# A change to a kernel

A Trainium2 kernel in Tile for eight cores. Each change is traced through the code before it is run; then its result is given, and at the end why.

## The inputs

From the reference program:

~~~python
kernel_name = 'mk_xattn_ffn_d1_seqx_r4_635667'
~~~

The reference program's inputs, by name, type and shape, before any split over the cores:

~~~text
x: bfloat16 [2, 1024, 256]
ctx_1024: bfloat16 [2, 64, 256]
L0_xattn_Wq: bfloat16 [256, 256]
L0_xattn_bq: bfloat16 [256]
L0_xattn_Wk: bfloat16 [256, 256]
L0_xattn_bk: bfloat16 [256]
L0_xattn_Wv: bfloat16 [256, 256]
L0_xattn_bv: bfloat16 [256]
L0_ffn_Wq: bfloat16 [256, 512]
L0_ffn_Wkv: bfloat16 [256, 1024]
L0_ffn_Ws: bfloat16 [256, 8]
L0_ffn_Wo: bfloat16 [8, 64, 256]
L0_ffn_bo: bfloat16 [8, 256]
~~~

## The kernel

This version passes the check below.

~~~python
import numpy as np
import concourse.bass as bass
from concourse import mybir
from concourse.libnrt import PhysicalAddress
from concourse.masks import make_identity
from concourse.replica_groups import (
    get_dma_mask_from_physical,
    logical_to_physical_core_id,
)
AF = mybir.ActivationFunctionType
ALU = mybir.AluOpType
AX = mybir.AxisListType
BF = mybir.dt.bfloat16
F32 = mybir.dt.float32
POOL = mybir.EngineType.Pool
SP = mybir.EngineType.SP
EPS = 1e-5
LOW, HIGH = 1e-25, 1e30
BRANCHING = [mybir.EngineType.PE, mybir.EngineType.Activation, mybir.EngineType.DVE]
SUMS = 8 * 128
CHIP = [list(range(8))]
PAIRS = 4
KV = 256 + 260
def input_shard_spec():
    return {
        "x": ("core_a", ("core_b", "hbm"), None),
        "ctx_1024": ("core_a", None, None),
    }
def _place(arm):
    rank = arm.logical % 8
    base = arm.logical - rank
    return rank, [logical_to_physical_core_id(base + q, arm.node_id_4) for q in range(8)]
class _InOrder:
    def __init__(self, tc, engine):
        self._tc, self._engine = tc, engine
    def __getattr__(self, name):
        call = getattr(self._engine, name)
        return lambda *a, **k: self._tc.keep_in_program_order(call(*a, **k))
def kernel(tc, ins, outs):
    nc = tc.nc
    pe, act, dve, pool = (_InOrder(tc, e) for e in (nc.tensor, nc.scalar, nc.vector, nc.gpsimd))
    out = outs[0]
    with (
        tc.sbuf_pool(name="const", bufs=1) as cp,
        tc.sbuf_pool(name="pt", bufs=3) as ptp,
        tc.psum_pool(name="ps", bufs=1) as pp,
    ):
        def sb(shape, name, dt=BF):
            return cp.tile(shape, dt, name=name)
        ctx = sb([64, 256], "ctx")
        x_sb = sb([128, 2, 256], "x_sb")
        wq = sb([128, 2, 256], "wq")
        wk = sb([128, 2, 256], "wk")
        wv = sb([128, 2, 256], "wv")
        bq = sb([128, 2], "bq")
        bv = sb([1, 256], "bv")
        wqf = sb([128, 2, 512], "wqf")
        wkvf = sb([128, 2, 1024], "wkvf")
        ws = sb([128, 2, 8], "ws")
        wo = sb([128, 4, 256], "wo")
        bo = sb([8, 256], "bo")
        for dst, src in (
            (wk, ins["L0_xattn_Wk"][:, :].rearrange("(k p) c -> p k c", p=128)),
            (ctx, ins["ctx_1024"][0]),
            (wq, ins["L0_xattn_Wq"][:, :].rearrange("(k p) c -> p k c", p=128)),
            (x_sb, ins["x"][0].rearrange("(p j) c -> p j c", j=2)),
            (wv, ins["L0_xattn_Wv"][:, :].rearrange("(k p) c -> p k c", p=128)),
            (bq, ins["L0_xattn_bq"][:].rearrange("(k p) -> p k", p=128)),
            (bv, ins["L0_xattn_bv"][:].unsqueeze(0)),
            (wkvf, ins["L0_ffn_Wkv"][:, :].rearrange("(k p) d -> p k d", p=128)),
            (wqf, ins["L0_ffn_Wq"][:, :].rearrange("(k p) d -> p k d", p=128)),
            (ws, ins["L0_ffn_Ws"][:, :].rearrange("(k p) h -> p k h", p=128)),
            (wo, ins["L0_ffn_Wo"][:, :, :].flatten().rearrange("(g p e) -> p g e", p=128, e=256)),
            (bo, ins["L0_ffn_bo"][:, :]),
        ):
            nc.sync.dma_start(out=dst[:], in_=src)
        nhalf = sb([128, 2], "nhalf", F32)
        dve.memset(nhalf[:], -0.5)
        warm = sb([128, 1], "warm")
        act.activation(warm[:], nhalf[:, 0:1], AF.Exp)
        ones = sb([128, 128], "ones")
        dve.memset(ones[:], 1.0)
        ident = sb([128, 128], "ident")
        make_identity(nc, ident[:])
        qz = [sb([128, PAIRS, 2, 128], f"qz{j}") for j in range(2)]
        for j in range(2):
            dve.memset(qz[j][:], 0.0)
        kvo = [sb([128, 2, KV], f"kvo{j}") for j in range(2)]
        kvr = [[sb([128, 3, KV], f"kvr{j}{g}") for g in range(2)] for j in range(2)]
        for j in range(2):
            pool.memset(kvo[j][:, :, 256:].rearrange("p g (b e) -> p g b e", e=65)[:, :, :, 64:65], 1.0)
        every = [sb([128, 8, 256], f"every{j}") for j in range(2)]
        identf = sb([128, 128], "identf", F32)
        pool.tensor_copy(identf[:], ident[:])
        def ps_s(shape, name, dt=F32):
            return pp.tile(shape, dt, name=name, tag="s", bufs=2)
        def ps_a(i, shape, name, dt=F32):
            return pp.tile(shape, dt, name=name, tag=f"a{i}")
        def ptr(out_ap, in_ap, n=128):
            pe.transpose(out_ap, in_ap, ident[:n, :n])
        def keep_warm(dump, n):
            for _ in range(n):
                pe.matmul(dump, ones[:], ones[:], start=True, stop=True, skip_group_check=True)
        kc_ps = ps_a(3, [128, 512], "kc_ps")
        keep_warm(kc_ps[:, 384:512], 18)
        wkT = sb([128, 2, 256], "wkT")
        wkT_ps = [ps_a(c, [128, 256], f"wkT_ps{c}", BF) for c in range(2)]
        for c in range(2):
            for k in range(2):
                ptr(wkT_ps[c][:, k * 128:(k + 1) * 128], wk[:, k, c * 128:(c + 1) * 128])
        ctxT_ps = ps_a(2, [128, 2, 64], "ctxT_ps", BF)
        for c in range(2):
            ptr(ctxT_ps[:, c], ctx[:, c * 128:(c + 1) * 128], 64)
        act.copy(wkT[:, 0], wkT_ps[0][:])
        dve.tensor_copy(wkT[:, 1], wkT_ps[1][:])
        ctxT = sb([128, 2, 64], "ctxT")
        dve.tensor_copy(ctxT[:], ctxT_ps[:])
        keep_warm(kc_ps[:, 384:512], 4)
        wqm = sb([128, 2], "wqm", F32)
        wqmb = sb([128, 2, 2], "wqmb")
        junk = sb([128, 256], "junk")
        for k in range(2):
            act.activation(junk[:], wq[:, k], AF.Copy, scale=-1.0 / 256, accum_out=wqm[:, k:k + 1])
        kcv = kc_ps[:, 0:128].rearrange("p (m s) -> p m s", m=2)
        for m in range(2):
            for k in range(2):
                pe.matmul(kcv[:, m], wkT[:, k, m * 128:(m + 1) * 128], ctxT[:, k], start=(k == 0), stop=(k == 1))
        kc = sb([128, 2, 2, 64], "kc")
        dve.tensor_copy(kc[:, 0], kcv)
        dve.tensor_tensor(kc[:, 1], kcv, kc[:, 0], op=ALU.subtract)
        pool.tensor_copy(wqmb[:, 0], wqm[:])
        pool.tensor_tensor(wqmb[:, 1], wqm[:], wqmb[:, 0], op=ALU.subtract)
        xT_ps = ps_s([128, 2, 256], "xT_ps", BF)
        for j in range(2):
            for c in range(2):
                ptr(xT_ps[:, c, j * 128:(j + 1) * 128], x_sb[:, j, c * 128:(c + 1) * 128])
        xT = sb([128, 2, 256], "xT")
        act.copy(xT[:], xT_ps[:])
        wvT_ps = ps_s([128, 2, 256], "wvT_ps", BF)
        for k in range(2):
            for c in range(2):
                ptr(wvT_ps[:, c, k * 128:(k + 1) * 128], wv[:, k, c * 128:(c + 1) * 128])
        wvT = sb([128, 2, 256], "wvT")
        act.copy(wvT[:], wvT_ps[:])
        st = [sb([128, 6], f"st{i}", F32) for i in range(4)]
        mv = sb([128, 4, 2], "mv", F32)
        rst = [sb([128, n], f"rs{i}", F32) for i, n in enumerate((2, 1, 1))]
        rs = [rst[0][:, 0:1], rst[0][:, 1:2], rst[1][:], rst[2][:]]
        def inverse_std(t, i, n):
            pool.tensor_scalar(t, mv[:, i:i + n, 1], EPS, None, op0=ALU.add)
            pool.tensor_tensor(t, t, nhalf[:, 0:n], op=ALU.pow)
        for j in range(2):
            dve.bn_stats(st[j][:], x_sb[:, j])
        for j in range(2):
            dve.bn_aggr(mv[:, j], st[j][:])
        inverse_std(rst[0][:], 0, 2)
        m_ps = ps_a(0, [128, 2, 64], "m_ps")
        for half in range(2):
            for m in range(2):
                for k in range(2):
                    pe.matmul(m_ps[:, m], wq[:, k, m * 128:(m + 1) * 128], kc[:, half, k], start=(half + m + k == 0), stop=False, skip_group_check=True)
        for a, b in ((0, 0), (1, 0), (0, 1)):
            for k in range(2):
                for m in range(2):
                    pe.matmul(m_ps[:, m], wqmb[:, a, k:k + 1].to_broadcast([128, 128]), kc[:, b, k], start=False, stop=(b + k == 2), skip_group_check=True)
        bqk_ps = ps_a(1, [128, 64], "bqk_ps")
        for half in range(2):
            for k in range(2):
                pe.matmul(bqk_ps[:], bq[:, k:k + 1].to_broadcast([128, 128]), kc[:, half, k], start=(half + k == 0), stop=(half + k == 2))
        m_sb = sb([128, 2, 2, 64], "m_sb")
        dve.tensor_copy(m_sb[:, 0], m_ps[:])
        dve.tensor_tensor(m_sb[:, 1], m_ps[:], m_sb[:, 0], op=ALU.subtract)
        bqk = sb([128, 64], "bqk", F32)
        act.copy(bqk[:], bqk_ps[:])
        vc_ps = ps_a(2, [128, 512], "vc_ps")
        for k in range(2):
            pe.matmul(vc_ps[:64, 0:256], ctxT[:, k], wvT[:, k], start=(k == 0), stop=False)
        pe.matmul(vc_ps[:64, 0:256], ones[0:1, 0:64], bv[:], start=False, stop=True)
        vc = sb([64, 2, 256], "vc")
        act.copy(vc[:, 0], vc_ps[:64, 0:256])
        t1 = sb([128, 2, 64], "t1", F32)
        nmax = sb([128, 2], "nmax", F32)
        pc = sb([128, 2, 64], "pc")
        pcs = sb([128, 2], "pcs", F32)
        pcr = sb([128, 2], "pcr", F32)
        pcT = sb([64, 2, 128], "pcT")
        x1 = sb([128, 2, 256], "x1", F32)
        h2 = sb([128, 2, 256], "h2")
        h2T = [sb([128, 2, 128], f"h2T{j}") for j in range(2)]
        mu2 = [mv[:, 2 + j, 0:1] for j in range(2)]
        for j in range(2):
            sc_ps = ps_a(3 - 3 * j, [128, 64], f"sc_ps{j}")
            for half in range(2):
                for k in range(2):
                    pe.matmul(sc_ps[:], xT[:, k, j * 128:(j + 1) * 128], m_sb[:, half, k], start=(half + k == 0), stop=(half + k == 2))
            dve.scalar_tensor_tensor(t1[:, j], sc_ps[:], rs[j], bqk[:], op0=ALU.mult, op1=ALU.add)
            dve.tensor_reduce(nmax[:, j:j + 1], t1[:, j], axis=AX.X, op=ALU.max, negate=True)
            act.activation(pc[:, j], t1[:, j], AF.Exp, bias=nmax[:, j:j + 1], accum_out=pcs[:, j:j + 1])
        dve.tensor_tensor(vc[:, 1], vc_ps[:64, 0:256], vc[:, 0], op=ALU.subtract)
        dump = ps_a(1, [128, 512], "dump")
        wsm_ps = dump[:, 128:136]
        for k in range(2):
            pe.matmul(wsm_ps, ones[:], ws[:, k], start=(k == 0), stop=(k == 1))
        wsf = sb([128, 2, 8], "wsf", F32)
        keep_warm(dump[:, 384:512], 8)
        pcT_ps = [dump[0:64, 0:64].bitcast(BF), ps_s([64, 128], "pcT_ps1", BF)[:]]
        for j in range(2):
            ptr(pcT_ps[j], pc[:, j])
        dve.tensor_copy(pcT[:, 0], pcT_ps[0])
        act.copy(pcT[:, 1], pcT_ps[1])
        for j in range(2):
            dve.reciprocal(pcr[:, j:j + 1], pcs[:, j:j + 1])
        dve.scalar_tensor_tensor(wsf[:], wsm_ps.unsqueeze(1).to_broadcast([128, 2, 8]), -1.0 / 256, ws[:], op0=ALU.mult, op1=ALU.add)
        av_ps = [ps_a(2 + j, [128, 256], f"av_ps{j}") for j in range(2)]
        for j in range(2):
            for half in range(2):
                pe.matmul(av_ps[j][:], pcT[:, j], vc[:, half], start=(half == 0), stop=(half == 1))
        keep_warm(dump[:, 384:512], 6)
        x1T = sb([128, 2, 2, 128], "x1T", F32)
        x1T_ps = [ps_a(0, [128, 2, 128], "x1T_ps0"), ps_s([128, 2, 128], "x1T_ps1")]
        for j in range(2):
            dve.scalar_tensor_tensor(x1[:, j], av_ps[j][:], pcr[:, j:j + 1], x_sb[:, j], op0=ALU.mult, op1=ALU.add)
            dve.bn_stats(st[2 + j][:], x1[:, j])
            dve.bn_aggr(mv[:, 2 + j], st[2 + j][:])
            inverse_std(rst[1 + j][:], 2 + j, 1)
            for c in range(2):
                pe.transpose(x1T_ps[j][:, c], x1[:, j, c * 128:(c + 1) * 128], identf[:])
            act.copy(x1T[:, j], x1T_ps[j][:])
            if j == 0:
                keep_warm(dump[:, 384:512], 7)
        def normalize(j):
            dve.tensor_scalar(h2[:, j], x1[:, j], mu2[j], rs[2 + j], op0=ALU.subtract, op1=ALU.mult)
        def turn_h2(j):
            h2T_ps = ps_s([128, 2, 128], f"h2T_ps{j}", BF) if j else ps_a(1, [128, 2, 128], f"h2T_ps{j}", BF)
            for c in range(2):
                ptr(h2T_ps[:, c], h2[:, j, c * 128:(c + 1) * 128])
            (dve.tensor_copy if j else act.copy)(h2T[j][:], h2T_ps[:])
        z = sb([128, 2, 8], "z", F32)
        z_ps = ps_a(2, [128, 2, 8], "z_ps")
        def logits(j):
            for k in range(2):
                pe.matmul(z_ps[:, j], x1T[:, j, k], wsf[:, k], start=(k == 0), stop=(k == 1))
        def project_k(j):
            k_ps = ps_a(3 - j, [128, PAIRS, 128], f"k_ps{j}")
            for p in range(PAIRS):
                for k in range(2):
                    pe.matmul(k_ps[:, p], wkvf[:, k, p * 128:(p + 1) * 128], h2T[j][:, k], start=(k == 0), stop=(k == 1))
            (dve.tensor_copy if j else act.copy)(
                kvo[j][:, :, 0:256].rearrange("p g (i n) -> p g i n", i=2), k_ps[:].rearrange("p (g i) n -> p g i n", g=2)
            )
        def project_v(j):
            v_ps = ps_a(0, [128, 512], "v_ps1") if j else ps_s([128, 512], "v_ps0")
            for k in range(2):
                pe.matmul(v_ps[:], h2T[j][:, k], wkvf[:, k, 512:1024], start=(k == 0), stop=(k == 1))
            (dve.tensor_copy if j else act.copy)(
                kvo[j][:, :, 256:].rearrange("p g (b e) -> p g b e", e=65)[:, :, :, 0:64],
                v_ps[:].rearrange("p (g b e) -> p g b e", g=2, e=64),
            )
        def project_q(j, q_ps, pairs):
            for i, p in enumerate(pairs):
                for k in range(2):
                    pe.matmul(q_ps[:, i], wqf[:, k, p * 128:(p + 1) * 128], h2T[j][:, k], start=(k == 0), stop=(k == 1))
        def pad_q(copy, j, q_ps, pairs, heads=range(2)):
            for h in heads:
                copy(qz[j][h * 64:(h + 1) * 64, pairs[0]:pairs[-1] + 1, h], q_ps[h * 64:(h + 1) * 64])
        normalize(0)
        logits(0)
        turn_h2(0)
        logits(1)
        normalize(1)
        for j in range(2):
            dve.tensor_scalar(z[:, j], z_ps[:, j], rs[2 + j], None, op0=ALU.mult)
        project_k(0)
        turn_h2(1)
        project_v(0)
        q0a = ps_a(0, [128, 2, 128], "q0a")
        project_q(0, q0a, (0, 1))
        pad_q(dve.tensor_copy, 0, q0a, (0, 1))
        q0b = ps_a(1, [128, 2, 128], "q0b")
        project_q(0, q0b, (2, 3))
        pad_q(act.copy, 0, q0b, (2, 3))
        project_k(1)
        units = []
        def own(t, j, pairs):
            units.extend((p, kvo[t][:, p // 2], j) for p in pairs)
        def remote(t, j, pairs):
            units.extend((p, kvr[t][p // 2][:, x], j) for p in pairs for x in range(3))
        own(0, 0, range(PAIRS))
        own(1, 0, range(PAIRS))
        own(0, 1, range(3))
        own(1, 1, range(3))
        remote(0, 0, range(PAIRS))
        remote(0, 1, range(2))
        remote(1, 0, range(PAIRS))
        remote(0, 1, (2,))
        remote(1, 1, range(3))
        own(0, 1, (3,))
        own(1, 1, (3,))
        remote(0, 1, (3,))
        remote(1, 1, (3,))
        last = {(u[0], u[2]): i for i, u in enumerate(units)}
        groups = [range(i, i + 4) for i in range(0, len(units), 4)]
        s_of, e_of = {}, {}
        def scores(i):
            s = s_of[i] = ps_s([128, 4, 2, 128], "s")
            for n, u in enumerate(groups[i]):
                p, src, j = units[u]
                pe.matmul(s[:, n], src[:, p % 2 * 128:(p % 2 + 1) * 128], qz[j][:, p], start=True, stop=True)
        def exps(i):
            e = e_of[i] = ptp.tile([128, 4, 2, 128], BF, name="e")
            act.activation(e[:], s_of.pop(i)[:], AF.Exp, scale=0.125)
        acc = [None] * 3
        opened = set()
        def acc_of(p, j):
            return acc[j][:, p] if p < 3 else acc[2][:, j]
        def values(i):
            e = e_of.pop(i)
            for n, u in enumerate(groups[i]):
                p, src, j = units[u]
                va = src[:, 256 + p % 2 * 130:256 + (p % 2 + 1) * 130].rearrange("p (h e) -> p h e", h=2)
                bank = j if p < 3 else 2
                for h in range(2):
                    pe.matmul(acc_of(p, j)[:, h], e[:, n, h], va[:, h], start=bank not in opened, stop=(u == last[p, j]), skip_group_check=True)
                    opened.add(bank)
        hs = sb([128, 2, 8], "hs", F32)
        hsb = sb([128, 2, 8], "hsb")
        hsT = sb([8, 2, 128], "hsT")
        ez = sb([128, 2, 8], "ez", F32)
        def head_scores():
            sg = sb([128, 2, 8], "sg", F32)
            dve.tensor_scalar(ez[:], ez[:], 1.0, None, op0=ALU.add)
            dve.reciprocal(sg[:], ez[:])
            top = sb([128, 2, 8], "top", F32)
            rest = sb([128, 2, 8], "rest", F32)
            for j in range(2):
                dve.max(top[:, j], sg[:, j])
            dve.memset(top[:, :, 3:8], 2.0)
            for j in range(2):
                dve.match_replace(out=rest[:, j], in_to_replace=top[:, j], in_values=sg[:, j], imm_value=-1.0)
            dve.scalar_tensor_tensor(hs[:], rest[:], 0.0, sg[:], op0=ALU.is_lt, op1=ALU.mult)
            dve.tensor_copy(hsb[:], hs[:])
        def turn_scores():
            hsT_ps = ps_a(1, [8, 2, 128], "hsT_ps", BF)
            for j in range(2):
                ptr(hsT_ps[:, j], hsb[:, j])
            dve.tensor_copy(hsT[:], hsT_ps[:])
        cnt = sb([128, 2, 2], "cnt", F32)
        onesf = sb([128, 1], "onesf", F32)
        pool.memset(onesf[:], 1.0)
        def in_range(js, bank):
            name = "".join(map(str, js))
            n_ps = ps_a(bank, [1, 1], f"n_ps{name}")
            cols = [cnt[:, j, i:i + 1] for j in js for i in range(2)]
            for i, col in enumerate(cols):
                pe.matmul(n_ps[:], col, onesf[:], start=(i == 0), stop=(i == len(cols) - 1))
            n_sb = sb([1, 1], f"n_sb{name}", mybir.dt.int32)
            dve.tensor_copy(n_sb[:], n_ps[:])
            return lambda engines: nc.values_load(n_sb[0:1, 0:1], engines=engines, min_val=0, max_val=len(js) * SUMS)
        def slow(j):
            srcs = [[kvo[t][:, p // 2] for t in range(2)] + [kvr[t][p // 2][:, x] for t in range(2) for x in range(3)] for p in range(PAIRS)]
            s_sb = sb([128, 1024], f"slow_s{j}", F32)
            e_sb = sb([128, 1024], f"slow_e{j}")
            eT = sb([128, 8, 128], f"slow_eT{j}")
            st1 = sb([128, 3], f"slow_st{j}", F32)
            o2s = sb([128, PAIRS, 2, 64], f"slow_o2{j}")
            o2Ts = sb([128, PAIRS, 128], f"slow_o2T{j}")
            for p in range(PAIRS):
                for h in range(2):
                    for c in range(2):
                        sl_ps = ps_a(1, [128, 4, 128], f"sl_ps{j}{p}{h}{c}")
                        for i in range(4):
                            pe.matmul(sl_ps[:, i], qz[j][:, p, h], srcs[p][c * 4 + i][:, p % 2 * 128:(p % 2 + 1) * 128], start=True, stop=True, skip_group_check=True)
                        dve.tensor_copy(s_sb[:, c * 512:(c + 1) * 512], sl_ps[:].rearrange("p i n -> p (i n)"))
                    dve.tensor_reduce(st1[:, 0:1], s_sb[:], axis=AX.X, op=ALU.max)
                    dve.tensor_scalar(st1[:, 0:1], st1[:, 0:1], -0.125, None, op0=ALU.mult)
                    act.activation(e_sb[:], s_sb[:], AF.Exp, bias=st1[:, 0:1], scale=0.125, accum_out=st1[:, 1:2])
                    eT_ps = ps_a(1, [128, 8, 128], f"eT_ps{j}{p}{h}", BF)
                    for i in range(8):
                        ptr(eT_ps[:, i], e_sb[:, i * 128:(i + 1) * 128])
                    dve.tensor_copy(eT[:], eT_ps[:])
                    so_ps = ps_a(3, [128, 64], f"so_ps{j}{p}{h}")
                    for i in range(8):
                        v0 = 256 + p % 2 * 130 + h * 65
                        pe.matmul(so_ps[:], eT[:, i], srcs[p][i][:, v0:v0 + 64], start=(i == 0), stop=(i == 7))
                    dve.reciprocal(st1[:, 2:3], st1[:, 1:2])
                    dve.tensor_tensor(st1[:, 2:3], st1[:, 2:3], hs[:, j, 2 * p + h:2 * p + h + 1], op=ALU.mult)
                    dve.tensor_scalar(o2s[:, p, h], so_ps[:], st1[:, 2:3], None, op0=ALU.mult)
            sT_ps = ps_a(1, [128, PAIRS, 128], f"sT_ps{j}", BF)
            for p in range(PAIRS):
                ptr(sT_ps[:, p], o2s[:, p].rearrange("p h e -> p (h e)"))
            dve.tensor_copy(o2Ts[:], sT_ps[:])
            sy_ps = ps_a(3, [128, 256], f"sy_ps{j}")
            pe.matmul(sy_ps[:], hsT[:, j], bo[:], start=True, stop=False)
            for p in range(PAIRS):
                pe.matmul(sy_ps[:], o2Ts[:, p], wo[:, p], start=False, stop=(p == PAIRS - 1))
            dve.tensor_tensor(y[j][:], sy_ps[:], x1[:, j], op=ALU.add)
        o2 = [sb([128, PAIRS, 2, 64], f"o2{j}") for j in range(2)]
        o2T = [sb([128, PAIRS, 128], f"o2T{j}") for j in range(2)]
        y = [sb([128, 256], f"y{j}") for j in range(2)]
        def weigh(j, p, n=1):
            a = acc[j][:, p:p + n] if p < 3 else acc[2][:, j:j + 1]
            w = sb([128, n, 2], f"w{j}{p}", F32)
            ok = sb([128, 2, n, 2], f"ok{j}{p}", F32)
            dve.reciprocal(w[:], a[:, :, :, 64])
            dve.tensor_scalar(ok[:, 0], a[:, :, :, 64], LOW, None, op0=ALU.is_gt)
            dve.tensor_tensor(w[:], w[:], hs[:, j, 2 * p:2 * (p + n)].rearrange("p (n h) -> p n h", h=2), op=ALU.mult)
            dve.scalar_tensor_tensor(ok[:, 1], a[:, :, :, 64], HIGH, ok[:, 0], op0=ALU.is_lt, op1=ALU.mult, accum_out=cnt[:, j, p // 3:p // 3 + 1])
            dve.tensor_tensor(o2[j][:, p:p + n], a[:, :, :, 0:64], w[:].unsqueeze(3).to_broadcast([128, n, 2, 64]), op=ALU.mult)
        def turn(j, p, n=1, copy=dve.tensor_copy):
            o2T_ps = ps_a(1, [128, n, 128], f"o2T_ps{j}{p}", BF)
            for i in range(n):
                ptr(o2T_ps[:, i], o2[j][:, p + i].rearrange("p h e -> p (h e)"))
            copy(o2T[j][:, p:p + n], o2T_ps[:])
        y_ps = [None, None]
        def open_y(j):
            y_ps[j] = ps_s([128, 256], "y_ps1") if j else ps_a(3, [128, 256], "y_ps0")
            pe.matmul(y_ps[j][:], hsT[:, j], bo[:], start=True, stop=False, skip_group_check=True)
        def project(j, p):
            pe.matmul(y_ps[j][:], o2T[j][:, p], wo[:, p], start=False, stop=(p == PAIRS - 1), skip_group_check=True)
        def add_up(j):
            dve.tensor_tensor(y[j][:], y_ps[j][:], x1[:, j], op=ALU.add)
        def send(cc, j, parts, sems):
            for arm in tc.SwitchCoreId([POOL], n=256):
                r, phys = _place(arm)
                for part, sem in zip(parts, sems):
                    if r:
                        cc.remote_dma_fused([
                            bass.RemoteDMATransfer(
                                dma_engine_mask=get_dma_mask_from_physical(phys[r], phys[0]),
                                srcs=[y[j][part]],
                                dsts=[bass.Dst(every[j][part, r, :], rid=arm.pa.rid, pnc=PhysicalAddress.from_phys(phys[0]).pnc, write_sem=sem.sem)],
                            )
                        ])
        rows = out[:, :, :].flatten().rearrange("(r p j f) -> j p r f", r=8, p=128, j=2)
        def store(cc, j, parts, sems):
            for part, sem in zip(parts, sems):
                cc.wait_inc(sem, 3 * 16 + 4 * 8, acquire=[every[j][part]])
                nc.sync.dma_start(out=rows[j, part, 1:8], in_=every[j][part, 1:8])
        side = {
            3: [head_scores],
            5: [turn_scores],
            10: [lambda: weigh(0, 0, 3), lambda: weigh(0, 3)],
            12: [lambda: turn(0, 0, 4), lambda: counts.append(in_range((0,), 3))],
            13: [lambda: weigh(1, 0, 3), lambda: open_y(0), lambda: [project(0, p) for p in range(PAIRS)]],
        }
        counts = []
        scores(0)
        exps(0)
        project_v(1)
        q1a = ps_a(1, [128, 2, 128], "q1a")
        project_q(1, q1a, (0, 1))
        pad_q(act.copy, 1, q1a, (0, 1))
        q1b = ps_a(3, [128, 2, 128], "q1b")
        project_q(1, q1b, (2, 3))
        pad_q(dve.tensor_copy, 1, q1b, (2, 3))
        scores(1)
        pieces = [(j, g) for j in range(2) for g in range(2)]
        with tc.collective(replica_groups=CHIP, shared_outs=[kvr[j][g][:] for j, g in pieces], sems=4) as cc:
            for arm in tc.SwitchCoreId([POOL], n=256):
                r, phys = _place(arm)
                first = r - r % 4
                mask = 0xFFFF
                for q in range(first, first + 4):
                    mask &= get_dma_mask_from_physical(phys[r], phys[q])
                assert mask == 0xFFFF
                for i, (j, g) in enumerate(pieces):
                    dsts = [
                        bass.Dst(
                            kvr[j][g][:, (r - q) % 4 - 1, :],
                            rid=arm.pa.rid,
                            pnc=PhysicalAddress.from_phys(phys[q]).pnc,
                            write_sem=cc.sems[i].sem,
                        )
                        for q in range(first, first + 4)
                        if q != r
                    ]
                    cc.remote_dma_fused([bass.RemoteDMATransfer(dma_engine_mask=mask, srcs=[kvo[j][:, g]], dsts=dsts)])
            for i, (j, g) in enumerate(pieces):
                cc.wait_inc(cc.sems[i], 48, acquire=[kvr[j][g][:]])
        act.activation(ez[:], z[:], AF.Exp, scale=-1.0)
        n = len(groups)
        acc[0] = ps_a(3, [128, 3, 2, 65], "acc0")
        acc[1] = ps_a(2, [128, 3, 2, 65], "acc1")
        acc[2] = ps_a(0, [128, 2, 2, 65], "acc2")
        for i in range(n - 1):
            if i:
                exps(i)
            if i + 2 < n:
                scores(i + 2)
            values(i)
            for f in side.get(i, ()):
                f()
        exps(n - 1)
        add_up(0)
        n0 = counts[0]([POOL])
        whole = [slice(0, 128)]
        halves = [slice(0, 64), slice(64, 128)]
        with tc.collective(replica_groups=CHIP, shared_outs=[t[:] for t in every], sems=3, stream="rows") as cc:
            for arm in tc.SwitchCoreId([POOL, SP], n=256):
                if _place(arm)[0] == 0:
                    nc.sync.dma_start(out=rows[0, :, 0], in_=y[0][:])
                    cc.wait_entry_barrier(synchronizes=[t[:] for t in every])
                    store(cc, 0, whole, cc.sems[0:1])
            with tc.If(n0 >= SUMS):
                send(cc, 0, whole, cc.sems[0:1])
            cc.rebase()
            values(n - 1)
            weigh(1, 3)
            turn(1, 0, 3, act.copy)
            load = in_range((0, 1), 3)
            n01 = load(BRANCHING)
            open_y(1)
            for p in range(3):
                project(1, p)
            turn(1, 3)
            project(1, 3)
            add_up(1)
            with tc.If(n01 < 2 * SUMS):
                slow(0)
                slow(1)
            send(cc, 1, halves, cc.sems[1:3])
            with tc.If(n0 < SUMS):
                send(cc, 0, whole, cc.sems[0:1])
            for arm in tc.SwitchCoreId([POOL, SP], n=256):
                if _place(arm)[0] == 0:
                    for j in range(2):
                        nc.sync.dma_start(out=rows[j, :, 0], in_=y[j][:])
                    store(cc, 1, halves, cc.sems[1:3])
~~~

## The check

Each version is built for the chip and then run in the instruction-level simulator with its race detector on. The run must end, and the outputs must be finite and agree with the reference within bounds. A version can fail by a data race, a semaphore race, a deadlock, NaN or inf, wrong values, a read of memory that it has not written, or a refusal by the build. The simulator fills memory that was never written with NaN and refuses most reads of bytes that still belong to an earlier tile. Tile gives a tile its slot at its first write; tiles of one tag take their slots in the order in which the code first writes them, while other ready work may be reordered; a deadlock over slots is found when the kernel is built.

## Change 1, to the kernel above

~~~diff
--- before.py
+++ after.py
@@ -305,7 +305,9 @@
             s = s_of[i] = ps_s([128, 4, 2, 128], "s")
             for n, u in enumerate(groups[i]):
                 p, src, j = units[u]
-                pe.matmul(s[:, n], src[:, p % 2 * 128:(p % 2 + 1) * 128], qz[j][:, p], start=True, stop=True)
+                for h in range(2):
+                    r = slice(h * 64, (h + 1) * 64)
+                    pe.matmul(s[:, n, h], src[r, p % 2 * 128:(p % 2 + 1) * 128], qz[j][r, p, h], start=True, stop=True)
         def exps(i):
             e = e_of[i] = ptp.tile([128, 4, 2, 128], BF, name="e")
             act.activation(e[:], s_of.pop(i)[:], AF.Exp, scale=0.125)
~~~

### Trace

1. The diff has one hunk, in `scores(i)`. One matmul per unit, `s[:, n]` from `src[:, ...]` (128 partitions) and `qz[j][:, p]` ([128, 2, 128]), becomes two. For h = 0 and 1, `r` is partitions 0-63 and 64-127, the stationary operand is `src[r, ...]` ([64, 128]), the moving operand is `qz[j][r, p, h]` ([64, 128]), and the output is `s[:, n, h]` ([128, 128] fp32). Tag "s", its 2 slots, all semaphores and the `exps` and `values` readers are untouched.

2. Are the numbers still the same? `pad_q` writes `qz[j][h * 64:(h + 1) * 64, pairs, h]` from `q_ps[h * 64:(h + 1) * 64]`, and `dve.memset(qz[j][:], 0.0)` leaves the opposite halves zero. The old product over 128 rows for head h therefore had nonzero terms only in rows `r`. The new product sums exactly those rows. `slow` still reads `qz[j][:, p, h]` over all rows, and the zeros remain. The values agree.

3. Are the operands legal? Both operands of h = 0 start at partition 0 and both of h = 1 start at partition 64. They are bf16 with K = 64, M = 128 and N = 128. The output covers 128 partitions and 512 bytes per partition, inside one bank. Each start is a legal row-tile position. Nothing here asks for a refusal.

4. Who writes the operands first? `kvo[0]` columns 0-255 come from `project_k(0)`, `kvr` from the collective with `wait_inc(cc.sems[i], 48, ...)`, and `qz` from the memset plus `pad_q`. The new slices are subsets of the old reads, so no byte is read that was not read before.

5. Layout of `s`: 4 x 2 x 128 x 4 bytes = 4096 bytes per partition, two banks. Each unit n takes 1024 bytes. Units 0 and 1 lie in the first bank and units 2 and 3 in the second. The output `s[:, n, 0]` starts at n * 1024 and `s[:, n, 1]` at n * 1024 + 512, so both halves of a unit always share one bank, on all four quadrants.

6. Do the start flags destroy anything? Each matmul has `start=True, stop=True`. The second clears the has_written bits of its bank, but not data, and no product accumulates later. That question closes at `start=True, stop=True` on every matmul.

7. Can the two matmuls of a unit run at once? Trace `scores(0)`, unit 0 (p = 0, `kvo[0][:, 0]`, j = 0). The h = 0 matmul uses array rows 0-63 and writes bytes 0-511 of bank 0. The h = 1 matmul uses rows 64-127 and writes bytes 512-1023 of the same bank. The Trainium skill's page "TensorE: Matmul & The Clock Gate" says that matmuls in distinct row groups overlap, starting about 4 ns apart; in-order start and completion does not keep their write streams apart.

8. Is that overlap allowed in one bank? The skill's page "PSUM — Partial Sum Buffer" says that different row tiles may not access one bank at the same time, that software must synchronise them, and that writes from different row tiles of one tiling mode into one bank and quadrant raise a collision; at 4 or more fp32 columns per matmul the error was measured. Here there are 128 columns.

9. Does something order the pair? `pe` is `_InOrder`, and `keep_in_program_order` fixes issue order only. Between two TensorE instructions Tile gives queue order and no wait, and row tiles of one bank are the exception in which queue order is not enough. No manual dependency or other engine's work sits between the two calls in the loop `for h in range(2)`. The pair stays unordered.

10. Other trips: unit 1 repeats it in bank 0, and its h = 0 also follows unit 0's h = 1 on the opposite row tile. Units 2 and 3 do so in the second bank. The units number 14 + 12 + 6 + 12 + 3 + 9 + 2 + 6 = 64, hence 16 groups, and every one, up to `scores(15)`, holds the same pattern.

11. Other neighbours: the K = 128 matmuls of `values` and `project_q` occupy all rows, so they share rows with either half. `exps` reads `s` with the usual dependency on all eight matmuls.

12. Weighing: values, operands, space and slots hold. The bank shared by two row tiles is met first, in the first unit of `scores(0)`, on every schedule. The forecast is a race report for a PSUM bank conflict between the h = 0 and h = 1 matmuls.

Verdict before the run: it fails with a data race (chance of passing: 6 in 100).

### Result

The version failed with a data race.

~~~text
concourse.bass_interp.WorkerRaceCondition: Worker process crashed during simulation: 1 (exit code 1), 2 (exit code 1), 3 (exit code 1), 4 (exit code 1), 5 (exit code 1), 6 (exit code 1), 7 (exit code 1), 8 (exit code 1)
Worker 1 raised bass_rust.PsumBankConflict: PSUM bank conflict (core 0): PE WRITE(s_424) and the earlier PE WRITE(s_424) both use PSUM bank 4, partitions 0-31, and nothing orders them: the earlier instruction is PE instruction #278 and engine PE is only synchronized with PE instructions through #252. PSUM collision: two Tensor Engine matmuls from different row tiles (stationary operands at SBUF partitions 0 and 64, tiling mode 64x128) write the same PSUM bank quadrant (partitions 0-127 and 0-127) without ordering. The PE array runs different row tiles of one tiling mode concurrently; on trn2 t [cut]
Prior Instruction I-425 :  PE Matmult wait:S[DVE_88]>=35 out=[dt.float32@s_424_set:[[1024, 128], [1, 128]]] in=[dt.bfloat16@qz0_138_set:[[1024, 64], [1, 128]], dt.bfloat16@kvo0_142_set:[[1032, 64], [1, 128]]] start_tensor_calc=True stop_tensor_calc=True tile_size=(64, 128) tile_position=(0, 0) ldweights=False  layer=timed_kernel
Current Instruction I-426 :  PE Matmult wait:S[DVE_88]>=36 out=[dt.float32@s_424_set+128:[[1024, 128], [1, 128]]] in=[dt.bfloat16@qz0_138_set+65664:[[1024, 64], [1, 128]], dt.bfloat16@kvo0_142_set+66048:[[1032, 64], [1, 128]]] start_tensor_calc=True stop_tensor_calc=True tile_size=(64, 128) tile_position=(64, 0) ldweights=False  layer=timed_kernel
Prior Instruction Traceback:
File "kernel.py", line 449, in kernel
scores(0)
File "kernel.py", line 310, in scores
pe.matmul(s[:, n, h], src[r, p % 2 * 128:(p % 2 + 1) * 128], qz[j][r, p, h], start=True, stop=True)
File "kernel.py", line 38, in <lambda>
return lambda *a, **k: self._tc.keep_in_prog
~~~

## Why change 1 failed

Another version passed the same check. Against the failing version:

~~~diff
--- before.py
+++ after.py
@@ -302,14 +302,14 @@
         groups = [range(i, i + 4) for i in range(0, len(units), 4)]
         s_of, e_of = {}, {}
         def scores(i):
-            s = s_of[i] = ps_s([128, 4, 2, 128], "s")
+            s = s_of[i] = ps_s([128, 2, 4, 128], "s")
             for n, u in enumerate(groups[i]):
                 p, src, j = units[u]
                 for h in range(2):
                     r = slice(h * 64, (h + 1) * 64)
-                    pe.matmul(s[:, n, h], src[r, p % 2 * 128:(p % 2 + 1) * 128], qz[j][r, p, h], start=True, stop=True)
+                    pe.matmul(s[:, h, n], src[r, p % 2 * 128:(p % 2 + 1) * 128], qz[j][r, p, h], start=True, stop=True)
         def exps(i):
-            e = e_of[i] = ptp.tile([128, 4, 2, 128], BF, name="e")
+            e = e_of[i] = ptp.tile([128, 2, 4, 128], BF, name="e")
             act.activation(e[:], s_of.pop(i)[:], AF.Exp, scale=0.125)
         acc = [None] * 3
         opened = set()
@@ -322,7 +322,7 @@
                 va = src[:, 256 + p % 2 * 130:256 + (p % 2 + 1) * 130].rearrange("p (h e) -> p h e", h=2)
                 bank = j if p < 3 else 2
                 for h in range(2):
-                    pe.matmul(acc_of(p, j)[:, h], e[:, n, h], va[:, h], start=bank not in opened, stop=(u == last[p, j]), skip_group_check=True)
+                    pe.matmul(acc_of(p, j)[:, h], e[:, h, n], va[:, h], start=bank not in opened, stop=(u == last[p, j]), skip_group_check=True)
                     opened.add(bank)
         hs = sb([128, 2, 8], "hs", F32)
         hsb = sb([128, 2, 8], "hsb")
~~~

The changed `scores` splits each unit into two K = 64 matmuls: h = 0 with operands on partitions 0-63, h = 1 on 64-127. These are different row tiles of the array. Their outputs `s[:, n, 0]` and `s[:, n, 1]` lie 512 bytes apart inside one 1024-byte unit of the [128, 4, 2, 128] fp32 tile, so they always share a 2 KiB bank and all four quadrants. `_InOrder` gives queue order only. The message names the first pair, I-425 at tile_position (0, 0) and I-426 at (64, 0), offset +128 elements, both from `scores(0)`, in PSUM bank 4.

The deciding rule is in the Trainium skill's PSUM page and repeated by the message: different row tiles of one tiling mode must not write one bank quadrant at the same time, and software must order them.

The repair's `ps_s([128, 2, 4, 128], "s")` with `s[:, h, n]` gives each head 2048 bytes, one whole bank, so the bank holds a single row tile's writes. The [128, 2, 4, 128] `e` and `e[:, h, n]` follow the new layout. That cures the conflict. In the first kernel one K = 128 matmul per unit used all rows.

A chip would be harmed: the skill page reports error 1004 measured for such pairs at 4 or more fp32 columns, and here there are 128.

The trace in hindsight. The forecast was right. Steps 7 to 9 decided it: overlapping row tiles, one bank, queue order only. 

Recounted: 4 x 2 x 128 x 4 = 4096 bytes, two banks; 14 + 12 + 6 + 12 + 3 + 9 + 2 + 6 = 64 units, 16 groups.

The result settles step 9's claim that nothing orders the pair: PE was synchronised with PE instructions only through #252, the earlier matmul being #278. It also settles step 3, since the build accepted the operands. The passing version, which keeps the half-row operands, supports step 2's equality of values. Later groups in step 10 were not run in the failing version. No step rested on left-out lines.

To carry over. When a full-K matmul is split into row halves, compute the byte offset of each half's output: two row tiles that write the same quadrants need different PSUM banks (or a wait or an explicit drain between them), because program order on TensorE does not separate their writes.
